# Scratch buffer used for the reciprocal of the squared key norms in the per-span beta preparation of the fused delta-rule and FFN block

A Trainium2 kernel in raw Bass, reviewed for correctness before it was run.

## The reference

~~~python
import numpy as np
import jax
import jax.numpy as jnp
def _softmax(x, axis=-1):
    return jax.nn.softmax(x, axis=axis)
def _gelu(x):
    return jax.nn.gelu(x, approximate=True)
def _silu(x):
    return jax.nn.silu(x)
def _sigmoid(x):
    return jax.nn.sigmoid(x)
def _layernorm(x, axis=-1, eps=1e-05):
    m = jnp.mean(x, axis=axis, keepdims=True)
    v = jnp.var(x, axis=axis, keepdims=True)
    return (x - m) / jnp.sqrt(v + eps)
def _scatter_add(tgt, idx, src, axis=0):
    return tgt.at[idx].add(src)
def _segment_sum(src, seg, n):
    return jax.ops.segment_sum(src, seg, n)
kernel_name = 'mk_prb_d1_jaxref_r4_e2b38f'
def setup_inputs(seed: int=0):
    np.random.seed(seed)
    _w = jnp.asarray
    def _L0_attn_setup():
        import jax, jax.numpy as jnp
        import numpy as np
        B, L, D, H = (2, 512, 512, 16)
        DH = D // H
        EPS = 1e-05
        def _delta_rule(q, k, v, beta):
            def step(S, inp):
                qt, kt, vt, bt = inp
                v_pred = jnp.einsum('bhk,bhkv->bhv', kt, S)
                delta = (vt - v_pred) * bt[..., None]
                S = S + kt[..., None] * delta[:, :, None, :]
                ot = jnp.einsum('bhk,bhkv->bhv', qt, S)
                return (S, ot)
            xs = (q.transpose(2, 0, 1, 3), k.transpose(2, 0, 1, 3), v.transpose(2, 0, 1, 3), beta.transpose(2, 0, 1))
            S0 = jnp.zeros(q.shape[:2] + (q.shape[-1], v.shape[-1]), q.dtype)
            _, o = jax.lax.scan(step, S0, xs)
            return o.transpose(1, 2, 0, 3)
        key = jax.random.key(seed)
        ks = jax.random.split(key, 6)
        s = 0.02
        return {'hidden_states': jax.random.normal(ks[0], (B, L, D), jnp.float32), 'Wq': jax.random.normal(ks[1], (D, D), jnp.float32) * s, 'Wk': jax.random.normal(ks[2], (D, D), jnp.float32) * s, 'Wv': jax.random.normal(ks[3], (D, D), jnp.float32) * s, 'Wb': jax.random.normal(ks[4], (D, H), jnp.float32) * s, 'o_norm_weight': jnp.ones((DH,), jnp.float32), 'Wo': jax.random.normal(ks[5], (D, D), jnp.float32) * s}
    _L0_attn_in = _L0_attn_setup()
    def _L0_ffn_setup():
        import jax, jax.numpy as jnp
        import numpy as np
        B, S, H, I = (1, 64, 512, 1536)
        def _quantized_matmul(x, w, scale):
            wq = w.astype(jnp.float8_e4m3fn).astype(x.dtype)
            y = jnp.einsum('bsi,io->bso', x, wq)
            return y * scale
        key = jax.random.key(seed)
        ks = jax.random.split(key, 7)
        return {'x': jax.random.normal(ks[0], (B, S, H), dtype=jnp.float32), 'gate_w': jax.random.normal(ks[1], (H, I), dtype=jnp.float32) * 0.02, 'up_w': jax.random.normal(ks[2], (H, I), dtype=jnp.float32) * 0.02, 'down_w': jax.random.normal(ks[3], (I, H), dtype=jnp.float32) * 0.02, 'gate_scale': jax.random.uniform(ks[4], (I,), dtype=jnp.float32, minval=0.5, maxval=1.5), 'up_scale': jax.random.uniform(ks[5], (I,), dtype=jnp.float32, minval=0.5, maxval=1.5), 'down_scale': jax.random.uniform(ks[6], (H,), dtype=jnp.float32, minval=0.5, maxval=1.5)}
    _L0_ffn_in = _L0_ffn_setup()
    _d = {'L0_attn_hidden_states': _L0_attn_in['hidden_states'], 'L0_attn_Wq': _L0_attn_in['Wq'], 'L0_attn_Wk': _L0_attn_in['Wk'], 'L0_attn_Wv': _L0_attn_in['Wv'], 'L0_attn_Wb': _L0_attn_in['Wb'], 'L0_attn_o_norm_weight': _L0_attn_in['o_norm_weight'], 'L0_attn_Wo': _L0_attn_in['Wo'], 'L0_ffn_gate_w': _L0_ffn_in['gate_w'], 'L0_ffn_up_w': _L0_ffn_in['up_w'], 'L0_ffn_down_w': _L0_ffn_in['down_w'], 'L0_ffn_gate_scale': _L0_ffn_in['gate_scale'], 'L0_ffn_up_scale': _L0_ffn_in['up_scale'], 'L0_ffn_down_scale': _L0_ffn_in['down_scale']}
    _x0 = _d['L0_attn_hidden_states']
    _d['L0_attn_hidden_states'] = jax.random.normal(jax.random.fold_in(jax.random.key(seed), 1), (2, 4096, 512), dtype=_x0.dtype)
    del _x0
    return _d
def reference(L0_attn_hidden_states, L0_attn_Wq, L0_attn_Wk, L0_attn_Wv, L0_attn_Wb, L0_attn_o_norm_weight, L0_attn_Wo, L0_ffn_gate_w, L0_ffn_up_w, L0_ffn_down_w, L0_ffn_gate_scale, L0_ffn_up_scale, L0_ffn_down_scale):
    def _L0_attn_ref(hidden_states, Wq, Wk, Wv, Wb, o_norm_weight, Wo):
        import jax, jax.numpy as jnp
        import numpy as np
        B, L, D, H = (2, 512, 512, 16)
        DH = D // H
        EPS = 1e-05
        def _delta_rule(q, k, v, beta):
            def step(S, inp):
                qt, kt, vt, bt = inp
                v_pred = jnp.einsum('bhk,bhkv->bhv', kt, S)
                delta = (vt - v_pred) * bt[..., None]
                S = S + kt[..., None] * delta[:, :, None, :]
                ot = jnp.einsum('bhk,bhkv->bhv', qt, S)
                return (S, ot)
            xs = (q.transpose(2, 0, 1, 3), k.transpose(2, 0, 1, 3), v.transpose(2, 0, 1, 3), beta.transpose(2, 0, 1))
            S0 = jnp.zeros(q.shape[:2] + (q.shape[-1], v.shape[-1]), q.dtype)
            _, o = jax.lax.scan(step, S0, xs)
            return o.transpose(1, 2, 0, 3)
        b, l, d = hidden_states.shape
        h = Wb.shape[1]
        dh = d // h
        q = hidden_states @ Wq
        k = hidden_states @ Wk
        v = jax.nn.silu(hidden_states @ Wv)
        def heads(x):
            return x.reshape(b, l, h, dh).transpose(0, 2, 1, 3)
        q, k, v = (heads(q), heads(k), heads(v))
        def l2n(x):
            n = jnp.sqrt(jnp.sum(x * x, axis=-1, keepdims=True))
            return x / jnp.maximum(n, 1e-12)
        q, k = (l2n(q), l2n(k))
        q = q * dh ** (-0.5)
        beta = jax.nn.sigmoid(hidden_states @ Wb).transpose(0, 2, 1)
        o = _delta_rule(q, k, v, beta)
        o = o.transpose(0, 2, 1, 3)
        o = o * jax.lax.rsqrt(jnp.mean(o * o, axis=-1, keepdims=True) + EPS)
        o = o * o_norm_weight
        return o.reshape(b, l, d) @ Wo
    def _L0_ffn_ref(x, gate_w, up_w, down_w, gate_scale, up_scale, down_scale):
        import jax, jax.numpy as jnp
        import numpy as np
        B, S, H, I = (1, 64, 512, 1536)
        def _quantized_matmul(x, w, scale):
            wq = w.astype(jnp.float8_e4m3fn).astype(x.dtype)
            y = jnp.einsum('bsi,io->bso', x, wq)
            return y * scale
        gate = jax.nn.silu(_quantized_matmul(x, gate_w, gate_scale))
        up = _quantized_matmul(x, up_w, up_scale)
        fuse = gate * up
        return _quantized_matmul(fuse, down_w, down_scale)
    x = L0_attn_hidden_states
    xn = _layernorm(x, axis=-1)
    x = x + _L0_attn_ref(xn, L0_attn_Wq, L0_attn_Wk, L0_attn_Wv, L0_attn_Wb, L0_attn_o_norm_weight, L0_attn_Wo) + _L0_ffn_ref(xn, L0_ffn_gate_w, L0_ffn_up_w, L0_ffn_down_w, L0_ffn_gate_scale, L0_ffn_up_scale, L0_ffn_down_scale)
    return x
_drawn_inputs = setup_inputs
def setup_inputs(seed=0):
    import zlib
    import numpy as np
    out = dict(_drawn_inputs(seed))
    spreads = {'L0_attn_o_norm_weight': (1.0, 0.2)}
    factors = {}
    for name, (base, spread) in spreads.items():
        noise = np.random.default_rng([zlib.crc32(name.encode()), seed]).standard_normal(out[name].shape)
        drawn = base * np.exp(spread * noise) if base else spread * noise
        out[name] = jnp.asarray(drawn.astype(out[name].dtype))
    for name, factor in factors.items():
        out[name] = (out[name] * factor).astype(out[name].dtype)
    return out
~~~

## The kernel before

This version failed with a data race:

~~~text
RaceCondition: Single-core race (core 0)
WRITE(newton) without proper synchronization with prior op READ(newton) which is Pool instruction #48, but this WRITE is only synchronized with Pool instructions through #30.
Prior Instruction I-8225 :  PL TensorTensor out=[dt.float32@ro_set:[[64, 128], [1, 64]]] in=[dt.float32@ro_set:[[64, 128], [1, 64]], dt.float32@newton_set:[[64, 128], [1, 64]]] op=AluOpType.mult  update:S[ro_ready]++1
Current Instruction I-9080 : DVE Reciprocal wait:S[v_step]>=6 out=[dt.float32@newton_set:[[64, 128], [1, 32]]] in=[dt.float32@ssk_set:[[64, 128], [1, 32]]]  update:S[v_step]++1
~~~

Parts that the change does not touch are left out, as marked.

~~~python
import concourse.bass as bass
from concourse import mybir
from contextlib import ExitStack
BATCH, LENGTH, DM = 2, 4096, 512
HEADS, DH = 16, 32
INNER = 1536
P = 128
SPAN_B = 256
SPANS = LENGTH // SPAN_B
TOK = BATCH * SPAN_B
TILES = TOK // P
CHUNK = 32
STEPS = SPAN_B // CHUNK
BC = BATCH * STEPS
QUADS = P // DH
MS = HEADS // QUADS
KT_ = DM // P
IC = INNER // P
LN_EPS = O_EPS = 1e-05
JOB_K, JOB_B, JOB_Q, JOB_V, JOB_WO, JOB_GU, JOB_DN = (0, 1, 5, 6), 2, (3, 4, 7, 8), (9, 10, 11, 12), 13, 17, 41
PROJECTIONS = 13
XT_BANKS = [0, 2, 3, 0]
NEXT_XT_BANK = 0
DENSE, XT_FIRST = 49, 4
XT_AT = {1: 0, 2: 1, 3: 2, 4: 3}
TILED = 32
DONE_UW, DONE_CHAIN = 8, 16
V_STEPS, P_STEPS = 154, 23
FUSE_RING = 4
SQUARE_SLOT = (2, 3, 0, 1)
LEAD = 14
OUT_AT = {15: 0, 17: 1, 18: 2, 20: 3}
VK_AT = 19
FUSE_AT = {22: 0, 24: 1, 27: 2, 30: 3, 33: 4, 37: 5, 41: 6}
NEWTONS = 3
GU_PIECES, PIECES = 2 * KT_, 2 * KT_ + 4
V_PIECES = 5
SQUARE_ORDER = (5, 6, 7, 0, 1, 2, 3, 4)
UNIT_AT = {1: 4, 2: 5, 3: 6}
def gate_up_job(half):
    return JOB_GU + half
def bank_of(job):
    return job % 4 if job < JOB_DN + 3 else JOB_DN % 4
# ... lines 44 to 51 left out
DONE = dense_order()
def delta_block_kernel(nc: bass.Bass, x: bass.AP, wq: bass.AP, wk: bass.AP, wv: bass.AP, wb: bass.AP,
# ... lines 54 to 56 left out
    ALU = mybir.AluOpType
    ACT = mybir.ActivationFunctionType
    AX = mybir.AxisListType.X
# ... lines 60 to 62 left out
    with ctx:
        def sb(name, shape, dt=F32):
            return ctx.enter_context(nc.sbuf_tensor(name, shape, dt))
        def sem(name):
            return ctx.enter_context(nc.semaphore(name))
# ... lines 68 to 89 left out
        tb = sb("tb", [P, MS, BC])
        beta = sb("beta", [P, MS * BC])
        ssk, ssq, sso = (sb(n, [P, MS * BC]) for n in ("ssk", "ssq", "sso"))
        rk, ro, newton = (sb(n, [P, MS * BC]) for n in ("rk", "ro", "newton"))
        q_scale = sb("q_scale", [P, 1])
        k_least = sb("k_least", [P, 1])
# ... lines 96 to 120 left out
        D = [ctx.enter_context(nc.psum_tensor(f"D{b}", [P, 512], F32)) for b in range(4)]
        T_all = ctx.enter_context(nc.psum_tensor("T", [P, 4, 512], F32))
        T = [T_all[:, b, :] for b in range(4)]
# ... lines 124 to 242 left out
        def _(pe):
# ... lines 244 to 277 left out
            def two_spans(it):
                for par in range(2):
                    def since(per_span, n=0):
                        return at_span(it, par, per_span, n)
                    def take(job):
# ... lines 283 to 298 left out
                        else:
                            half = before - JOB_GU
                            pe.wait_ge(f_ready if half % 2 else sg_ready, since(IC, half // 2 + 1))
                        return bank_of(job)
                    def project(job):
# ... lines 304 to 313 left out
                        last.then_inc(dense_done, 1)
                    def gate_up(half):
                        bank = take(gate_up_job(half))
                        ic, side = divmod(half, 2)
                        c = side * INNER + ic * P
                        for k in range(KT_):
# ... lines 320 to 357 left out
                    pe.wait_ge(p_rounded, GU_PIECES - V_PIECES)
                    for half in range(2 * IC):
                        gate_up(half)
                    pe.wait_ge(kt_ready, since(MS, MS))
                    pe.wait_ge(vk_ready, since(1, 1))
# ... lines 363 to 533 left out
        def _(pool):
# ... lines 535 to 566 left out
            def inverse_root(x, y, step, after_last):
                for n in range(NEWTONS):
                    if n:
                        after_last()
                    step(nc.gpsimd.tensor_tensor(newton[:, :], y, y, ALU.mult))
                    after_last()
                    step(nc.gpsimd.tensor_tensor(newton[:, :], newton[:, :], x, ALU.mult))
                    after_last()
                    step(nc.gpsimd.tensor_scalar(newton[:, :], newton[:, :], -0.5, 1.5, ALU.mult, ALU.add))
                    after_last()
                    last = nc.gpsimd.tensor_tensor(y, y, newton[:, :], ALU.mult)
                    if n < NEWTONS - 1:
                        step(last)
                return last
            def o_norm(it, par, step, after_last):
                pool.wait_ge(sso_ready, at_span(it, par, 1, 1))
                inverse_root(sso[:, :], ro[:, :], step, after_last).then_inc(ro_ready, 1)
            def o_low(it, par):
                pool.wait_ge(ohi_ready, at_span(it, par, 1, 1))
                nc.gpsimd.tensor_tensor(o_lo, o_wide.rearrange("p (m n) -> p m n", m=MS), o_hi, ALU.subtract).then_inc(olo_ready, 1)
            def two_spans(it):
                for par in range(2):
                    def since(per_span, n=0):
                        return at_span(it, par, per_span, n)
                    steps = [0]
                    def step(ins):
                        ins.then_inc(p_step, 1)
                        steps[0] += 1
                    def after_last():
                        pool.wait_ge(p_step, since(P_STEPS, steps[0]))
                        pool.nop(nofuse=True)
                    pool.wait_ge(xt_lo_ready, since(TILES, TILES))
                    pool.nop(nofuse=True)
                    nc.gpsimd.memset(t_flat, 0.0).then_inc(zero_ready, 1)
                    o_norm(it, par, step, after_last)
                    o_low(it, par)
                    pool.wait_ge(ssk_ready, since(1, 1))
                    step(inverse_root(ssk[:, :], rk[:, :], step, after_last))
                    after_last()
                    nc.gpsimd.tensor_tensor(rk[:, :], rk[:, :], ssk[:, :], ALU.mult).then_inc(k_norm_ready, 1)
                    def low_part(ic):
                        pool.wait_ge(fhi_ready, since(IC, ic + 1))
                        pool.nop(nofuse=True)
                        nc.gpsimd.tensor_tensor(f_lo[:, ic, :], fuse[:, ic % FUSE_RING, :], f_hi[:, ic, :],
                                                ALU.subtract).then_inc(flo_ready, 1)
                    for ic in range(IC):
                        if ic == 8:
                            pool.wait_ge(var_ready, since(1, 2))
                            nc.gpsimd.tensor_tensor(rstd[:, :], var_e[:, :], neg_half[:, 0:TILES], ALU.pow).then_inc(rstd_ready, 1)
                        low_part(ic)
                    assert steps[0] == P_STEPS, steps
                    def add_down(j):
                        pool.wait_ge(dn_ready, since(TILES, j + 1))
                        pool.nop(nofuse=True)
                        nc.gpsimd.tensor_tensor(xs[:, par, j, :], xs[:, par, j, :], fuse[:, j % 2, :], ALU.add).then_inc(acc_ready, 1)
                    for j in range(TILES):
                        add_down(j)
            two_spans(0)
            with pool.Fori(1, SPANS // 2) as it:
                two_spans(it)
        @block.vector
        def _(dve):
            def layer_norm_stats(j, par):
                return nc.vector.bn_stats(stats[:, j, :], xs[:, par, j, :])
            def layer_norm_apply(j, par):
                return nc.vector.tensor_scalar(xn[:, j, :], xs[:, par, j, :], mv[:, j, 0:1], rstd[:, j:j + 1],
                                               ALU.subtract, ALU.mult)
            def low_xt(j, bank):
                nc.vector.tensor_tensor(xt_lo[:, :, j * P:(j + 1) * P], D[bank][:, :].rearrange("p (k n) -> p k n", k=KT_),
                                        xt_hi[:, :, j * P:(j + 1) * P], ALU.subtract).then_inc(xt_lo_ready, 1)
            done = [0]
            def one(ins):
                ins.then_inc(set_v, 1)
                done[0] += 1
                dve.wait_ge(set_v, done[0])
            dve.wait_ge(x_loaded, 32)
            for j in range(TILES):
                one(layer_norm_stats(j, 0))
            for j in range(TILES):
                one(nc.vector.bn_aggr(mv[:, j, :], stats[:, j, :]))
            nc.vector.tensor_scalar(var_e[:, :], mv[:, :, 1], LN_EPS, None, ALU.add).then_inc(var_ready, 1)
            dve.wait_ge(rstd_ready, 1)
            for j in range(TILES):
                layer_norm_apply(j, 0).then_inc(xn_ready, 1)
            for j in range(TILES):
                dve.wait_ge(xt_hi_ready, j + 1)
                low_xt(j, XT_BANKS[j])
            def rounding_unit(n):
                w, c = raw[slot(n)], magic[slot(n)]
                i = n if n < V_PIECES else n - V_PIECES
                dve.wait_ge(stage_loaded[slot(n)], 16 * (i // 2 + 1))
                one(nc.vector.tensor_scalar(c.bitcast(I32), w.bitcast(I32), 0x7F800000, None, ALU.bitwise_and))
                return nc.vector.tensor_scalar(c, c, 2.0 ** -6, 1.5 * 2.0 ** 20, ALU.max, ALU.mult)
            def p_unit(i):
                if i >= 2:
                    dve.wait_ge(p_rounded, i - 1)
                rounding_unit(V_PIECES + i).then_inc(unit_ready, 1)
            flat = lambda t: t[:, :, :].rearrange("p n d -> p (n d)")
            one(nc.vector.memset(w_hi[:, :, 3 * DM:], 0.0))
            for n, src in enumerate((flat(qt), flat(kt), flat(vt), wb_raw[:, :, :].rearrange("p k c -> p (k c)"), flat(pt))):
                if n in (0, 2, 4):
                    p_unit(n // 2)
                dve.wait_ge(w_loaded[n], 16)
                if n == 4:
                    dve.wait_ge(small_loaded, 16 * 7)
                    one(nc.vector.tensor_scalar(flat(pt), flat(pt), onw4[:, :], None, ALU.mult))
                nc.vector.tensor_reduce(amax[:, n:n + 1], src, AX, ALU.max, apply_absolute_value=True).then_inc(amax_ready, 1)
            dve.wait_ge(amax_summed, 1)
            one(nc.vector.tensor_scalar(amax_all[:, :], amax_all[:, :], 2.0 ** -100, None, ALU.max))
            one(nc.vector.tensor_scalar(amax_e[:, :].bitcast(I32), amax_all[:, :].bitcast(I32), 0x7F800000, None, ALU.bitwise_and))
            one(nc.vector.tensor_scalar(w_scale[:, :].bitcast(I32), amax_e[:, :].bitcast(I32), -1.0, float((254 + 13) << 23),
                                        ALU.mult, ALU.add))
            one(nc.vector.tensor_scalar(w_inv[:, :].bitcast(I32), amax_e[:, :].bitcast(I32), float(13 << 23), None, ALU.subtract))
            one(nc.vector.tensor_scalar(q_scale[:, :], w_inv[:, 0:1], float(DH) ** -0.5, None, ALU.mult))
            one(nc.vector.tensor_scalar(k_least[:, :], w_scale[:, 1:2], 1e-12, 2.0 ** 60, ALU.mult, ALU.min))
            one(nc.vector.tensor_tensor(k_least[:, :], k_least[:, :], k_least[:, :], ALU.mult))
            nc.vector.tensor_scalar(w_inv[:, 3:4], w_inv[:, 3:4], 0.5, None, ALU.mult).then_inc(scales_ready, 1)
            wb_out = w_hi[:, :, 3 * DM:].rearrange("p k (h q) -> p k h q", q=32)
            wb_in = wb_raw[:, :, :].rearrange("p k (m h) -> p k h m", h=QUADS)
            for k in range(KT_):
                one(nc.vector.tensor_scalar(wb_out[:, k, :, 0:MS], wb_in[:, k], w_scale[:, 3:4], None, ALU.mult))
            for k in range(KT_):
                ins = nc.vector.scalar_tensor_tensor(wb_out[:, k, :, MS:2 * MS], wb_in[:, k], w_scale[:, 3:4],
                                                     wb_out[:, k, :, 0:MS], ALU.mult, ALU.subtract)
            ins.then_inc(proj_ready, 1)
            for n, src in enumerate((qt, kt, vt)):
                dve.wait_ge(hi_ready, n + 1)
                nc.vector.scalar_tensor_tensor(w_lo[:, :, n * DM:(n + 1) * DM],
                                               flat(src).rearrange("p (k c) -> p k c", k=KT_), w_scale[:, n:n + 1],
                                               w_hi[:, :, n * DM:(n + 1) * DM], ALU.mult, ALU.subtract).then_inc(proj_ready, 1)
                if n == 2:
                    p_unit(3)
            dve.wait_ge(hi_ready, 4)
            nc.vector.scalar_tensor_tensor(wo_lo[:, :, :], flat(pt).rearrange("p (k c) -> p k c", k=KT_), w_scale[:, 4:5],
                                           wo_hi[:, :, :], ALU.mult, ALU.subtract).then_inc(proj_ready, 1)
            dve.wait_ge(proj_ready, 5)
            for n in range(V_PIECES):
                one(rounding_unit(n))
                round_piece(nc.vector, n, one).then_inc(v_rounded, 1)
                dve.wait_ge(v_rounded, n + 1)
                if n in UNIT_AT:
                    p_unit(UNIT_AT[n])
            one(nc.vector.memset(state[:, :, :, :], 0.0))
            dve.wait_ge(consts, 4 + QUADS)
            nc.vector.memset(ssq[:, :], 1.0).then_inc(ffn_ready, 1)
            dve.wait_ge(ffn_ready, 1)
            per_token = lambda s: s[:, :].unsqueeze(2).to_broadcast([P, MS * BC, DH])
            def gate_up_bound():
                dve.wait_ge(norms_full, GU_PIECES)
                one(nc.vector.tensor_reduce(bound[:, :], T[0][:, 0:2 * IC * KT_].rearrange("p (k c) -> p c k", k=KT_), AX, ALU.add))
                one(nc.vector.tensor_tensor(b_a[:, :], bound[:, 0:IC], bound[:, IC:], ALU.mult))
                for s in (gs, gs, us, us):
                    one(nc.vector.tensor_tensor(b_a[:, :], b_a[:, :], s[:, :], ALU.mult))
                nc.vector.tensor_scalar(b_a[:, :], b_a[:, :], float(DM) ** 2, None, ALU.mult).then_inc(bound2_ready, 1)
            def gate_up_scale():
                dve.wait_ge(bound_ready, 1)
                one(nc.vector.tensor_scalar(b_b[:, :], b_b[:, :], 2.0 ** -60, 2.0 ** 100, ALU.max, ALU.min))
                one(nc.vector.tensor_scalar(b_a[:, :].bitcast(I32), b_b[:, :].bitcast(I32), 0x7F800000, None, ALU.bitwise_and))
                one(nc.vector.tensor_scalar(row_fs[:, :].bitcast(I32), b_a[:, :].bitcast(I32), -1.0, float((254 + 14) << 23), ALU.mult, ALU.add))
                one(nc.vector.tensor_scalar(row_inv[:, :].bitcast(I32), b_a[:, :].bitcast(I32), float(14 << 23), None, ALU.subtract))
                one(nc.vector.tensor_tensor(usf[:, :], us[:, :], row_fs[:, :], ALU.mult))
            def root_guess(x, y):
                return nc.vector.tensor_scalar(y.bitcast(I32), x.bitcast(I32), -0.5, float(0x5F3759DF), ALU.mult, ALU.add)
            def o_sums(it, par, after, step):
                dve.wait_ge(o_sq, at_span(it, par, 1, 1))
                after(step(nc.vector.tensor_reduce(sso[:, :], o_sqs, AX, ALU.add, apply_transpose=True)))
                after(step(nc.vector.scalar_tensor_tensor(sso[:, :], sso[:, :], 1.0 / DH, ssq[:, :], ALU.mult, ALU.add)))
                root_guess(sso[:, :], ro[:, :]).then_inc(sso_ready, 1)
            def o_scale(it, par, after, step):
                dve.wait_ge(ro_ready, at_span(it, par, 1, 1))
                after(step(nc.vector.transpose(o_sqs, per_token(ro))))
                nc.vector.scalar_tensor_tensor(o_wide, o_wide, q_scale[:, :], mt[:, :], ALU.mult, ALU.mult).then_inc(on_ready, 1)
            def two_spans(it, first=False):
                for par in range(2):
                    def since(per_span, n=0):
                        return at_span(it, par, per_span, n)
                    steps = [0]
                    def step(ins):
                        ins.then_inc(v_step, 1)
                        steps[0] += 1
                        return steps[0]
                    def after(n):
                        dve.wait_ge(v_step, since(V_STEPS, n))
                    def full(job):
                        dve.wait_ge(dense_done, since(DENSE, XT_FIRST + DONE["job", job] + 1))
                        return bank_of(job)
                    def group(t, m):
                        return flat(t)[:, m * TOK:(m + 1) * TOK]
                    def k_sum(m):
                        dve.wait_ge(k_sq, since(MS, m + 1))
                        step(nc.vector.tensor_reduce(ssk[:, m * BC:(m + 1) * BC], k_sqs[m].rearrange("p (n t) -> p n t", t=CHUNK),
                                                     AX, ALU.add, apply_transpose=True))
                    def k_to_tokens(m):
                        dve.wait_ge(kwide_ready, since(MS, m + 1))
                        nc.vector.transpose(kt[:, m * BC:(m + 1) * BC, :], kq[:, m * BC:(m + 1) * BC, 0, :]).then_inc(kt_ready, 1)
                    def v_to_tokens(m):
                        bank = full(JOB_V[m])
                        nc.vector.transpose(group(vt, m), D[bank][:, :]).then_inc(v_raw, 1)
                    def b_to_tokens():
                        bank = full(JOB_B)
                        nc.vector.transpose(bt[:, :, :].rearrange("p c q -> p (c q)"), D[bank][:, :]).then_inc(b_raw, 1)
                        dve.wait_ge(b_raw, since(1, 1))
                        nc.vector.tensor_tensor(tb[:, :, :], bt[:, :, 0:MS].rearrange("p c m -> p m c"),
                                                bt[:, :, MS:2 * MS].rearrange("p c m -> p m c"), ALU.add).then_inc(b_summed, 1)
                    def beta_over_k(s):
                        half = slice(32 * s, 32 * s + 32)
                        after(steps[0])
                        step(nc.vector.tensor_scalar(ssk[:, half], ssk[:, half], k_least[:, :], None, ALU.max))
                        dve.wait_ge(tb_ready, since(1, 1))
                        step(nc.vector.tensor_scalar(beta[:, half], tb[:, :, :].rearrange("p m c -> p (m c)")[:, half], 0.5, 0.5,
                                                     ALU.mult, ALU.add))
                        after(steps[0])
                        step(nc.vector.reciprocal(newton[:, half], ssk[:, half]))
                        after(steps[0])
                        step(nc.vector.tensor_tensor(beta[:, half], beta[:, half], newton[:, half], ALU.mult))
                        after(steps[0])
                        dve.wait_ge(zero_ready, since(1, 1))
                        nc.vector.transpose(diagonal(s), beta[:, half]).then_inc(diag_ready, 1)
                    def q_sum(m):
                        dve.wait_ge(q_sq, since(MS, m + 1))
                        step(nc.vector.tensor_reduce(ssq[:, m * BC:(m + 1) * BC], pt[:, m * BC:(m + 1) * BC, :], AX, ALU.add,
                                                     apply_transpose=True))
                    diagonal = lambda s: t_flat[:, 1024 * s:1024 * (s + 1):CHUNK + 1]
                    def read_grams(s):
                        problems = slice(32 * s, 32 * s + 32)
                        dve.wait_ge(tiled_done, since(TILED, 4 * s + 4))
                        nc.vector.transpose(m_prob[:, s], grams[:, :, 0, :].rearrange("p n j -> p j n")).then_inc(m_ready, 1)
                        nc.vector.tensor_tensor(pt[:, problems, :], grams[:, :, 1, :],
                                                causal[:, :].unsqueeze(1).to_broadcast([P, 32, CHUNK]), ALU.mult).then_inc(p_ready, 1)
                        dve.wait_ge(m_ready, since(2, s + 1))
                        dve.wait_ge(diag_ready, since(2, s + 1))
                        solved[s] = step(nc.vector.tensor_tensor(m_prob[:, s], m_prob[:, s],
                                                                 diagonal(s).unsqueeze(1).to_broadcast([P, CHUNK, CHUNK]), ALU.mult))
                    solved = [0, 0]
                    if first and par == 0:
                        gate_up_bound()
                    o_sums(it, par, after, step)
                    k_sum(0)
                    k_to_tokens(0)
                    k_sum(1)
                    b_to_tokens()
                    beta_over_k(0)
                    k_to_tokens(1)
                    o_scale(it, par, after, step)
                    if first and par == 0:
                        gate_up_scale()
                    q_sum(0)
                    q_sum(1)
                    read_grams(0)
                    def fuse_tile(ic):
                        bank = full(gate_up_job(2 * ic + 1))
                        dve.wait_ge(sg_ready, since(IC, ic + 1))
                        dve.wait_ge(flo_ready, since(IC, max(0, ic + 1 - FUSE_RING)))
                        nc.vector.scalar_tensor_tensor(fuse[:, ic % FUSE_RING, :], D[bank][:, :], usf[:, ic:ic + 1], sg[:, ic % 2, :],
                                                       ALU.mult, ALU.mult).then_inc(f_ready, 1)
                    columns = lambda j: (CHUNK - 1 - j, j + 1)
                    def row_products(s, j):
                        shape = [P, *columns(j)]
                        tmp = outer_v[:, 256 * s:256 * s + shape[1] * shape[2]].rearrange("p (i c) -> p i c", c=shape[2])
                        after(solved[s])
                        solved[s] = step(nc.vector.tensor_tensor(tmp, m_prob[:, s, j, j + 1:].unsqueeze(2).to_broadcast(shape),
                                                                 t_prob[:, s, j, 0:shape[2]].unsqueeze(1).to_broadcast(shape), ALU.mult))
                    def off_rows(s, j):
                        rows, cols = columns(j)
                        tmp = outer_v[:, 256 * s:256 * s + rows * cols].rearrange("p (i c) -> p i c", c=cols)
                        rest = t_prob[:, s, j + 1:, 0:cols]
                        after(solved[s])
                        solved[s] = step(nc.vector.tensor_tensor(rest, rest, tmp, ALU.subtract))
                    def solve_steps(j0, j1):
                        for j in range(j0, j1):
                            row_products(0, j)
                            off_rows(0, j)
                    def t_transposed(s):
                        after(solved[s])
                        nc.vector.transpose(tt[:, 32 * s:32 * s + 32, :].rearrange("p n t -> p t n"), t_prob[:, s]).then_inc(tt_ready, 1)
                    def read_w(g):
                        dve.wait_ge(tiled_done, since(TILED, DONE_UW + g + 1))
                        nc.vector.transpose(kq[:, 8 * g:8 * g + 8, 0, :],
                                            T[g % 4][:, :].rearrange("p (n a d) -> p n a d", n=8, a=2)[:, :, 0, :]).then_inc(w_ready, 1)
                    def add_out(j):
                        bank = full(JOB_WO + j)
                        y = xs[:, 1 - par, j, :]
                        nc.vector.scalar_tensor_tensor(y, D[bank][:, :], w_inv[:, 4:5], y, ALU.mult, ALU.add).then_inc(wo_added, 1)
                    solo = {0: lambda: k_sum(2), 1: lambda: k_to_tokens(2), 2: lambda: k_sum(3), 3: lambda: k_to_tokens(3),
                            4: lambda: beta_over_k(1), 5: lambda: q_sum(2), 7: lambda: q_sum(3), 9: lambda: v_to_tokens(0),
                            LEAD - 1: lambda: v_to_tokens(1)}
                    for j in range(LEAD):
                        row_products(0, j)
                        off_rows(0, j)
                        if j in solo:
                            solo[j]()
                        if j == 4:
                            root_guess(ssk[:, :], rk[:, :]).then_inc(ssk_ready, 1)
                        if j == 8:
                            after(steps[0])
                            step(nc.vector.tensor_scalar(ssq[:, :], ssq[:, :], 1e-24, O_EPS, ALU.max, ALU.mult))
                    read_grams(1)
                    v_to_tokens(2)
                    v_to_tokens(3)
                    dve.wait_ge(acc_ready, since(TILES, 0))
                    for j in range(LEAD, CHUNK - 1 + LEAD):
                        sets = [(s, j - s * LEAD) for s in range(2) if j - s * LEAD < CHUNK - 1]
                        for s, i in sets:
                            row_products(s, i)
                        for s, i in sets:
                            off_rows(s, i)
                        if j in OUT_AT:
                            add_out(OUT_AT[j])
                        if j == VK_AT:
                            dve.wait_ge(v_ready, since(MS, MS))
                            dve.wait_ge(k_norm_ready, since(1, 1))
                            nc.vector.tensor_tensor(vt[:, :, :], vt[:, :, :], per_token(rk), ALU.mult).then_inc(vk_ready, 1)
                        if j in FUSE_AT:
                            fuse_tile(FUSE_AT[j])
                        if j == CHUNK - 1:
                            t_transposed(0)
                    t_transposed(1)
                    dve.wait_ge(x_loaded, since(32, 64))
                    dve.nop(nofuse=True)
                    for j in range(TILES):
                        step(layer_norm_stats(j, 1 - par))
                    fuse_tile(7)
                    after(steps[0])
                    dve.nop(nofuse=True)
                    for j in range(TILES):
                        step(nc.vector.bn_aggr(mv[:, j, :], stats[:, j, :]))
                    after(steps[0])
                    nc.vector.tensor_scalar(var_e[:, :], mv[:, :, 1], LN_EPS, None, ALU.add).then_inc(var_ready, 1)
                    fuse_tile(8)
                    fuse_tile(9)
                    dve.wait_ge(rstd_ready, since(1, 2))
                    dve.wait_ge(tt_ready, since(2, 2))
                    for j in range(TILES):
                        layer_norm_apply(j, 1 - par).then_inc(xn_ready, 1)
                        if j == 1:
                            fuse_tile(10)
                    fuse_tile(11)
                    for g in range(8):
                        read_w(g)
                    def read_down(j):
                        bank = full(JOB_DN + j)
                        if j == 0:
                            dve.wait_ge(flo_ready, since(IC, IC))
                        dve.wait_ge(acc_ready, since(TILES, max(0, j - 1)))
                        nc.vector.tensor_tensor(fuse[:, j % 2, :], D[bank][:, :], ds_row[:, :], ALU.mult).then_inc(dn_ready, 1)
                    for c in range(STEPS):
                        blocks = lambda tmp: tmp[:, 0:256].rearrange("p (b m t) -> p b m t", b=BATCH, m=MS)
                        dve.wait_ge(tiled_done, since(TILED, DONE_CHAIN + 2 * c + 1))
                        nc.vector.transpose(blocks(outer_v), chain_banks(c)[:, :, :, 0, :]).then_inc(ws_read, 1)
                        if c == 0:
                            dve.wait_ge(u_ready, since(8, 8))
                        dve.wait_ge(ws_read, since(STEPS, c + 1))
                        u = u_v[:, :, c]
                        nc.vector.tensor_tensor(u, u, blocks(outer_v), ALU.subtract).then_inc(r_ready, 1)
                        dve.wait_ge(tiled_done, since(TILED, DONE_CHAIN + 2 * c + 2))
                        nc.vector.transpose(blocks(outer_p), chain_banks(c)[:, :, :, 2, :]).then_inc(ds_read, 1)
                        dve.wait_ge(ds_read, since(STEPS, c + 1))
                        nc.vector.tensor_tensor(state[:, :, :, :], state[:, :, :, :], blocks(outer_p), ALU.add).then_inc(s_ready, 1)
                        if c in XT_AT:
                            dve.wait_ge(xt_hi_ready, since(TILES, TILES + XT_AT[c] + 1))
                            low_xt(XT_AT[c], NEXT_XT_BANK)
                        if c in (2, 4, 6):
                            read_down(c // 2 - 1)
                    read_down(3)
                    assert steps[0] == V_STEPS, steps
            two_spans(0, first=True)
            with dve.Fori(1, SPANS // 2) as it:
                two_spans(it)
            count = [0]
            def step(ins):
                ins.then_inc(v_step, 1)
                count[0] += 1
                return count[0]
            def after(n):
                dve.wait_ge(v_step, V_STEPS * SPANS + n)
            groups = [slice(m * TOK, (m + 1) * TOK) for m in range(MS)]
            for m in range(MS):
                dve.wait_ge(o_sq, SPANS + m + 1)
                n = step(nc.vector.tensor_reduce(sso[:, m * BC:(m + 1) * BC], o_sqs[:, m * BC:(m + 1) * BC, :], AX, ALU.add,
                                                 apply_transpose=True))
            after(n)
            after(step(nc.vector.scalar_tensor_tensor(sso[:, :], sso[:, :], 1.0 / DH, ssq[:, :], ALU.mult, ALU.add)))
            after(step(root_guess(sso[:, :], ro[:, :])))
            for n in range(NEWTONS):
                after(step(nc.vector.tensor_tensor(newton[:, :], ro[:, :], ro[:, :], ALU.mult)))
                after(step(nc.vector.scalar_tensor_tensor(newton[:, :], newton[:, :], -0.5, sso[:, :], ALU.mult, ALU.mult)))
                after(step(nc.vector.scalar_tensor_tensor(ro[:, :], newton[:, :], 1.5, ro[:, :], ALU.add, ALU.mult)))
            for m in range(MS):
                after(step(nc.vector.transpose(pt[:, m * BC:(m + 1) * BC, :], per_token(ro)[:, m * BC:(m + 1) * BC, :])))
                nc.vector.scalar_tensor_tensor(o_wide[:, groups[m]], o_wide[:, groups[m]], q_scale[:, :], flat(pt)[:, groups[m]],
                                               ALU.mult, ALU.mult).then_inc(on_ready, 1)
            for m in range(MS):
                dve.wait_ge(ohi_ready, SPANS + m + 1)
                nc.vector.tensor_tensor(o_lo[:, m, :], o_wide[:, groups[m]], o_hi[:, m, :], ALU.subtract).then_inc(olo_ready, 1)
            dve.wait_ge(acc_ready, TILES * SPANS)
            for j in range(TILES):
                dve.wait_ge(dense_done, XT_FIRST + SPANS * DENSE + j + 1)
                y = xs[:, 1, j, :]
                nc.vector.scalar_tensor_tensor(y, D[j][:, :], w_inv[:, 4:5], y, ALU.mult, ALU.add).then_inc(wo_added, 1)
_INS = ['L0_attn_hidden_states', 'L0_attn_Wq', 'L0_attn_Wk', 'L0_attn_Wv', 'L0_attn_Wb', 'L0_attn_o_norm_weight',
        'L0_attn_Wo', 'L0_ffn_gate_w', 'L0_ffn_up_w', 'L0_ffn_down_w', 'L0_ffn_gate_scale', 'L0_ffn_up_scale',
        'L0_ffn_down_scale']
def kernel(**inputs):
    import numpy as _np
    import concourse.bacc as _bacc
    from concourse import mybir as _mybir
    from concourse.bass_utils import run_bass_kernel_spmd as _run
    nc = _bacc.Bacc("TRN2", target_bir_lowering=False, num_devices=1)
    arrays, args = {}, []
    for name in _INS:
        a = _np.ascontiguousarray(inputs[name])
        arrays[f"in_{name}_dram"] = a
        args.append(nc.dram_tensor(f"in_{name}_dram", a.shape, _mybir.dt.from_np(a.dtype), kind="ExternalInput").ap())
    out = nc.dram_tensor("out_0_dram", (BATCH, LENGTH, DM), _mybir.dt.float32, kind="ExternalOutput").ap()
    delta_block_kernel(nc, *args, out)
# ... lines 982 to 984 left out
~~~

## The change

The Vector engine divides beta by the squared key norm while Pool runs the Newton iteration for the output normalisation, and Pool keeps its intermediates in `newton`. The change gives the Vector reciprocal a different place: the half of `rk` that matches the half of `ssk` being inverted. `rk` carries nothing at that point of a span, because its root guess is written only after both halves of beta are finished. The arithmetic, the instruction count and the semaphore counts stay as they were.

~~~diff
--- before.py
+++ after.py
@@ -775,11 +775,11 @@
                         dve.wait_ge(tb_ready, since(1, 1))
                         step(nc.vector.tensor_scalar(beta[:, half], tb[:, :, :].rearrange("p m c -> p (m c)")[:, half], 0.5, 0.5,
                                                      ALU.mult, ALU.add))
                         after(steps[0])
-                        step(nc.vector.reciprocal(newton[:, half], ssk[:, half]))
+                        step(nc.vector.reciprocal(rk[:, half], ssk[:, half]))
                         after(steps[0])
-                        step(nc.vector.tensor_tensor(beta[:, half], beta[:, half], newton[:, half], ALU.mult))
+                        step(nc.vector.tensor_tensor(beta[:, half], beta[:, half], rk[:, half], ALU.mult))
                         after(steps[0])
                         dve.wait_ge(zero_ready, since(1, 1))
                         nc.vector.transpose(diagonal(s), beta[:, half]).then_inc(diag_ready, 1)
                     def q_sum(m):
~~~

## The check

The check is the build for the chip, then a run in the instruction-level simulator with its race detector on. The run must end, and the outputs must be finite and agree with the reference within bounds. The ways it can end:

A. it passes
B. a data race: two accesses to the same memory (SBUF, PSUM or DRAM) that nothing orders, a PSUM bank conflict among them
C. a semaphore race: a wait that different increments can meet, or an increment or clear that is not ordered with a wait and can change what the wait sees
D. deadlock or hang: instructions wait on each other for ever, whether the build finds the cycle, the simulator stops, or the run times out
E. NaN or inf turns up in an output or on the way
F. wrong values: finite, but they differ from the reference by more than the check allows
G. a read of memory that was never written or still holds another tile's data, or an access out of bounds
H. the build refuses the kernel: no space, an operand or instruction that the hardware rules do not allow, or a check of the builder such as low-precision accumulation
I. the chip stops the program with an error

## The review, before the run

The reported race was DVE `reciprocal(newton[:, half], ...)` at `v_step>=6` against Pool's last `o_norm` instruction. `beta_over_k(0)` runs before `o_scale`, and `o_scale` is where DVE first waits for `ro_ready`. The questions are whether `rk` is free at both calls of `beta_over_k`, and whether `newton` is now clean.

**`rk` within a span.** `beta_over_k(0)` writes and reads columns 0:32; `beta_over_k(1)` does the same with 32:64 at `j == 4`. The read is behind `after(steps[0])`, so the read-after-write is closed. The multiply is itself a step, and another `after(steps[0])` follows it before the diagonal transpose. `root_guess(ssk[:, :], rk[:, :])` is also at `j == 4`, but is issued after `solo[j]()`. It therefore comes after that wait and overwrites a finished scratch. Pool touches `rk` only after `ssk_ready`, which this `root_guess` increments. No half of `rk` must survive from `beta_over_k(0)` to `beta_over_k(1)`.

**`rk` across spans.** Pool's last access is the `rk * ssk` multiply that increments `k_norm_ready`. Every earlier Pool step of that chain is waited for by `after_last()`. DVE waits `k_norm_ready, since(1, 1)` at `VK_AT`, long before the next span's reciprocal. The remaining reader is DVE's own `vt * per_token(rk)`, which increments `vk_ready`. PE waits for `vk_ready` before the later tiled jobs, and DVE waits for those in `read_w` and in the chain. The next reciprocal is thus ordered even without relying on engine order. This holds for `two_spans(0)`, for both parities and for the `Fori` trips.

**`newton`.** In the span code only Pool now uses it. Inside `inverse_root` each step is followed by `after_last()`. Between `o_norm`'s final read, which carries `ro_ready`, and the first `newton` write of the key chain stand `ohi_ready` and `ssk_ready`. DVE raises `ssk_ready` only after waiting for `ro_ready`. In the next span, `newton`'s last key-chain reader has been waited for before the final `rk * ssk`. The tail on DVE writes `newton` after the last span's `k_norm_ready` wait.

**Other buffers in the `sso_ready` to `ro_ready` window.** Pool touches `sso`, `ro` and `newton`. DVE touches `k_sqs`, `ssk`, `kt`, `kq`, `D`, `bt`, `tb`, `k_least`, `beta`, `rk` and `t_flat`. The visible names do not overlap. `t_flat` is guarded by `zero_ready`, and its memset by `xt_lo_ready`.

**Counts.** The number of `step` calls on DVE is unchanged, so `V_STEPS` of 154 still holds. Pool has 11 steps for `o_norm` and 12 for the key chain, which gives 23 = `P_STEPS`.

**Deadlock.** No wait is added or moved. Pool's `zero_ready` memset precedes `o_norm`, so `beta_over_k(0)` does not depend on `ro_ready`.

**Shapes, dtype, initialisation.** `rk` and `newton` come from the same `sb(n, [P, MS * BC])` line, 64 columns each. The scratch is written before it is read.

**Numerics.** The same reciprocal and multiply run on the same `ssk`, already raised to at least `k_least`.

**Least trust.** The earlier run stopped in span 0 at `v_step>=6`, so that report says nothing about the code behind it. The position of `o_scale` after `beta_over_k(0)` matters most. It writes `o_sqs` and reads `mt`, whose aliases are in omitted lines. The Activation order behind `ohi_ready` is also not shown. `q_sum(0)` reading `pt`, followed by `read_grams(0)` writing it, relies on DVE's own order for a write after a read. None of this is altered, and no visible line shows a conflict.

A 77%, B 12%, C 1%, D 3%, E 1%, F 4%, G 1%, H 1%, I 0%.

Forecast: A

## The result

The version failed with a data race.

~~~text
RaceCondition: Single-core race (core 0)
WRITE(kpv) without proper synchronization with prior op READ(kpv) which is DVE instruction #109, but this WRITE is only synchronized with DVE instructions through #108.
Prior Instruction I-9104 : DVE TensorReduce wait:S[q_sq]>=1 out=[dt.float32@ssq_set:[[64, 128], [1, 16]]] in=[dt.float32@kpv_set:[[6144, 128], [32, 16], [1, 32]]] op=AluOpType.add axis=AxisListType.X apply_transpose=True  update:S[v_step]++1
Current Instruction I-9109 : DVE TensorTensor out=[dt.float32@kpv_set:[[6144, 128], [1, 1024]]] in=[dt.float32@T_set+32:[[2048, 128], [64, 32], [1, 32]], dt.float32@causal_set:[[32, 128], [0, 32], [1, 32]]] op=AluOpType.mult  update:S[p_ready]++1
~~~

## The repair

A later version passed the same check. Against the failing version:

~~~diff
--- before.py
+++ after.py
@@ -778,25 +778,28 @@
                         after(steps[0])
                         step(nc.vector.reciprocal(rk[:, half], ssk[:, half]))
                         after(steps[0])
                         step(nc.vector.tensor_tensor(beta[:, half], beta[:, half], rk[:, half], ALU.mult))
                         after(steps[0])
                         dve.wait_ge(zero_ready, since(1, 1))
                         nc.vector.transpose(diagonal(s), beta[:, half]).then_inc(diag_ready, 1)
                     def q_sum(m):
                         dve.wait_ge(q_sq, since(MS, m + 1))
-                        step(nc.vector.tensor_reduce(ssq[:, m * BC:(m + 1) * BC], pt[:, m * BC:(m + 1) * BC, :], AX, ALU.add,
+                        q_summed[m // 2] = step(nc.vector.tensor_reduce(ssq[:, m * BC:(m + 1) * BC], pt[:, m * BC:(m + 1) * BC, :], AX, ALU.add,
                                                      apply_transpose=True))
+                    q_summed = [0, 0]
                     diagonal = lambda s: t_flat[:, 1024 * s:1024 * (s + 1):CHUNK + 1]
                     def read_grams(s):
                         problems = slice(32 * s, 32 * s + 32)
                         dve.wait_ge(tiled_done, since(TILED, 4 * s + 4))
+                        dve.wait_ge(on_ready, since(1, 1))
                         nc.vector.transpose(m_prob[:, s], grams[:, :, 0, :].rearrange("p n j -> p j n")).then_inc(m_ready, 1)
+                        after(q_summed[s])
                         nc.vector.tensor_tensor(pt[:, problems, :], grams[:, :, 1, :],
                                                 causal[:, :].unsqueeze(1).to_broadcast([P, 32, CHUNK]), ALU.mult).then_inc(p_ready, 1)
                         dve.wait_ge(m_ready, since(2, s + 1))
                         dve.wait_ge(diag_ready, since(2, s + 1))
                         solved[s] = step(nc.vector.tensor_tensor(m_prob[:, s], m_prob[:, s],
                                                                  diagonal(s).unsqueeze(1).to_broadcast([P, CHUNK, CHUNK]), ALU.mult))
                     solved = [0, 0]
                     if first and par == 0:
                         gate_up_bound()
~~~

## Which parts matter

Each of these was run through the same check:

- only the part of the repair at lines 787 to 789 (from `step(nc.vector.tensor_reduce(ssq[:, m * BC:(m + 1) * BC], pt[:, m * BC`) of the failing version: failed with a data race, as before

## Why

The fault lies in lines that the change did not touch. `q_sum(0)` and `q_sum(1)` read `pt[:, m * BC:(m + 1) * BC, :]`, problems 0:16 and 16:32. `read_grams(0)` then writes `pt[:, problems, :]` with `problems` = 0:32, over both ranges. In the message these are the `TensorReduce` reading `kpv` as `[[32, 16], [1, 32]]` and the `TensorTensor` writing 1024 elements of it. `S[q_sq]>=1`, with sixteen output columns from offset 0, makes the read `q_sum(0)` of span 0.

All three instructions are on DVE in program order, and the detector asks for a semaphore wait as well. The `v_step` counts of span 0 show that no `v_step` wait covers the reads:

- `o_sums` makes steps 1 and 2, and the two `k_sum` calls make 3 and 4.
- `beta_over_k(0)` makes 5 to 8. Its reciprocal waits for 6, as the earlier message says.
- The transpose in `o_scale` is step 9, and DVE waits for it.
- `q_sum(0)` and `q_sum(1)` are steps 10 and 11. No `v_step` wait before the write reaches either.

From `q_sum(0)` to the write DVE waits only for `q_sq` and `tiled_done`, and the message shows that neither covers the read. In the first span `gate_up_scale()` stands between `o_scale` and `q_sum(0)`, and each of its instructions is waited for through `set_v`. That fits "synchronized with DVE instructions through #108" with the read at #109, although the number of the `usf` multiply is not printed.

The move of the reciprocal to `rk` did its own job. The run no longer reports `newton` and goes on from I-9080 to I-9109. The second race was already in the earlier version, behind the point where that version stopped.

In the repair, `after(q_summed[s])` in front of the `pt` write removes the reported race. `q_summed[m // 2]` keeps the count of the later `q_sum` of each half. For s = 0 in span 0 DVE now waits for `v_step` 11, which both reads must have reached. This is a real completion wait, so it cures the missing order. It cannot add a deadlock, because both reads are issued earlier on the same engine.

The lines that fill `q_summed` and set it to `[0, 0]` only record a number for that wait and emit nothing new. The run with lines 787 to 789 alone failed as before, which agrees. The wait itself needs them.

`dve.wait_ge(on_ready, since(1, 1))` cannot have removed this race. The instruction that raises `on_ready` is issued before `q_sum(0)`, so waiting for it does not reach the read. The wait stands before the `m_prob` transpose, so it orders that write after the last instruction of `o_scale`, which reads `mt` and writes `o_wide`. In the first span the waits of `gate_up_scale()` already cover that instruction. Later spans have no such call, and their last visible `v_step` wait comes before it. A clash there through shared memory is plausible, but the layouts of `m_prob`, `mt` and `o_wide` are left out.

For s = 1, `after(q_summed[1])` adds nothing. `after(steps[0])` at `j == 8` already follows `q_sum(3)` at `j == 7`.

The evidence does not settle whether the `on_ready` wait is needed. The repair without that line is not run.

## On a chip

Harm is doubtful. The Trainium skill, "VectorE: DVE Perf Modes", measured stale data for an unsynchronised read after a write and saw it vanish with one intervening DVE op; here the `m_prob` transpose stands between the reads and the write. That page measures no write after a read between two instructions, so nothing shown proves the unwaited order safe or harmful.

## The review in hindsight

The review found the exact pair and let it go: "`q_sum(0)` reading `pt`, followed by `read_grams(0)` writing it, relies on DVE's own order for a write after a read. None of this is altered, and no visible line shows a conflict." It listed the pair under least trust, but its forecast of a pass took it that DVE's own order would satisfy the detector and that unaltered code was safe code.

The second assumption clashes with its own remark that the earlier report "says nothing about the code behind it". The first clashes with its treatment of `rk`, which it showed to be ordered "even without relying on engine order". `pt` did not get that test.

The code showed the conflict: problems 0:16 and 16:32 are read, and 0:32 are written. Counting `v_step` gives 10 and 11 for the two reads, while the last `v_step` wait before the write is for 9. The only waits between the first read and the write are `q_sq` and `tiled_done`, and nothing visible makes either wait for the reads. The second half shows the contrast, with `after(steps[0])` at `j == 8` after `q_sum(3)`.

The analysis of `rk` and `newton` was right: that race did not come back.

## What to carry to other kernels

When a change removes one reported race, the code behind the old stopping point was not checked by the run that stopped there, so it needs the same tracing as changed lines. In this check, a write after a read on DVE with no wait that covers the read was reported as a race. Count the step of the reader and compare it with the last count waited for before the write.
